# A change to a kernel

A Trainium2 kernel in raw Bass. Each change is traced through the code before it is run; then its result is given, and at the end why.

## The inputs

From the reference program:

~~~python
kernel_name = 'mk_xattn_seq_d1_seqx_r4_8824ba'
_drawn_inputs = setup_inputs
def setup_inputs(seed: int=0):
    np.random.seed(seed)
    _w = jnp.asarray
    def _rec_inputs():
        import jax
        import jax.numpy as jnp
        _rk = jax.random.key(seed)
        x = -0.000719 + 1.001 * jax.random.normal(jax.random.fold_in(_rk, 1), (8, 512, 320), jnp.float32)
        _lenS = 512 - jax.random.randint(jax.random.fold_in(_rk, 7), (8,), 0, max(1, 512 // 4) + 1, jnp.int32)
        _lenS2 = 64 - jax.random.randint(jax.random.fold_in(_rk, 8), (8,), 0, max(1, 64 // 4) + 1, jnp.int32)
        _ctx_2048P = jax.random.normal(jax.random.fold_in(_rk, 11), (8, 16, 512), jnp.float32)
        _ctx_2048c = jax.random.dirichlet(jax.random.fold_in(_rk, 511), 0.3 * jnp.ones((16,), jnp.float32), (8, 64))
        _ctx_2048t = jnp.einsum('bsk,bkd->bsd', _ctx_2048c, _ctx_2048P)
        _ctx_2048t = _ctx_2048t * jax.lax.rsqrt(jnp.mean(jnp.square(_ctx_2048t)) + 1e-12) * 0.953939
        ctx_2048 = 0.00257118 + 0.99863 * (_ctx_2048t + 0.3 * jax.random.normal(jax.random.fold_in(_rk, 611), (8, 64, 512), jnp.float32))
        fside_S_0 = jax.random.uniform(jax.random.fold_in(_rk, 12), (512,), jnp.float32, 0.0, 0.999706)
        return (x, ctx_2048, fside_S_0)
    x, ctx_2048, fside_S_0 = _rec_inputs()
    def _L0_xattn_setup():
        import jax, jax.numpy as jnp
        import numpy as np
        HEADS = 20
        NUM_TOKENS = 4
        IP_SCALE = 1.0
        SEM_SCALE = 0.5
        RESCALE = 1.0
        EPS = 1e-12
        def _l2norm(x, axis=-1):
            n = jnp.sqrt(jnp.sum(x * x, axis=axis, keepdims=True))
            return x / jnp.maximum(n, EPS)
        key = jax.random.key(seed)
        ks = jax.random.split(key, 10)
        B, S, C = (2, 256, 320)
        T, E = (81, 512)
        inp = {'hidden_states': jax.random.normal(ks[0], (B, S, C), jnp.float32), 'encoder_hidden_states': jax.random.normal(ks[1], (B, T, E), jnp.float32), 'spatial_mask': jax.random.uniform(ks[2], (S,), jnp.float32), 'W_q': jax.random.normal(ks[3], (C, C), jnp.float32) * C ** (-0.5), 'W_k': jax.random.normal(ks[4], (E, C), jnp.float32) * E ** (-0.5), 'W_v': jax.random.normal(ks[5], (E, C), jnp.float32) * E ** (-0.5), 'W_k_ip': jax.random.normal(ks[6], (E, C), jnp.float32) * E ** (-0.5), 'W_v_ip': jax.random.normal(ks[7], (E, C), jnp.float32) * E ** (-0.5), 'W_out': jax.random.normal(ks[8], (C, C), jnp.float32) * C ** (-0.5), 'b_out': jnp.zeros((C,), jnp.float32)}
        return inp
    _L0_xattn_all = _L0_xattn_setup()
    _L0_xattn_in = {k: v for k, v in _L0_xattn_all.items() if k in ('W_q', 'W_k', 'W_v', 'W_k_ip', 'W_v_ip', 'W_out', 'b_out')}
    del _L0_xattn_all
    return {'x': x, 'ctx_2048': ctx_2048, 'fside_S_0': fside_S_0, 'L0_xattn_W_q': _L0_xattn_in['W_q'], 'L0_xattn_W_k': _L0_xattn_in['W_k'], 'L0_xattn_W_v': _L0_xattn_in['W_v'], 'L0_xattn_W_k_ip': _L0_xattn_in['W_k_ip'], 'L0_xattn_W_v_ip': _L0_xattn_in['W_v_ip'], 'L0_xattn_W_out': _L0_xattn_in['W_out'], 'L0_xattn_b_out': _L0_xattn_in['b_out']}
def setup_inputs(seed=0):
    import zlib
    import numpy as np
    out = dict(_drawn_inputs(seed))
    spreads = {'L0_xattn_b_out': (0.0, 0.1)}
    factors = {}
    for name, (base, spread) in spreads.items():
        noise = np.random.default_rng([zlib.crc32(name.encode()), seed]).standard_normal(out[name].shape)
        drawn = base * np.exp(spread * noise) if base else spread * noise
        out[name] = jnp.asarray(drawn.astype(out[name].dtype))
    for name, factor in factors.items():
        out[name] = (out[name] * factor).astype(out[name].dtype)
    return out
~~~

## The kernel

This version passes the check below. Parts that the changes do not touch are left out, as marked.

~~~python
import math
from contextlib import ExitStack
import concourse.bass as bass
from concourse import mybir
F32 = mybir.dt.float32
F32R = mybir.dt.float32r
ALU = mybir.AluOpType
ACT = mybir.ActivationFunctionType
AX_X = mybir.AxisListType.X
P = 128
HEADS = 20
NIP = 4
SEM_SCALE = 0.5
EPS = 1e-12
GROUP = 4
DMA = 16
def xattn_kernel(nc, x, ctx_tokens, ip_mask, w_q, w_k, w_v, w_k_ip, w_v_ip, w_out, b_out, out):
    B, S, C = x.shape
    _, TOK, E = ctx_tokens.shape
    T = TOK - NIP
    D = C // HEADS
    SCALE = D ** -0.5
    TILES = S // P
    HALVES = TILES // 2
    HALF = 2 * P
# ... lines 26 to 28 left out
    EC = E // P
    QC = -(-C // P)
    QROWS = [min(P, C - P * m) for m in range(QC)]
    PAIRS = B // 2
    NDIF = NIP - 1
    TABW = T + NDIF + D + 1
    FINW = NDIF + D + 1
    ALL_UNITS, ALL_TILES, ALL_HALVES = B * UNITS, B * TILES, B * HALVES
    XRING, YRING, SRING, ARING = 5, TILES, TILES, TILES
    ERING, TRING = 5, 4
    SLEAD, LEAD, TLEAD = 4, 3, 2
    HPC = P // D
# ... lines 41 to 46 left out
    PLAIN = len(POST) - 2
# ... lines 48 to 50 left out
    with es:
# ... lines 52 to 55 left out
        def sem(name):
            return es.enter_context(nc.semaphore(name))
        place_ctx = sb("place_ctx", [P, PAIRS * E])
        place_w = sb("place_w", [P, 4 * EC * C])
        place_ctxT = sb("place_ctxT", [P, 2 * EC * B * TOK])
# ... lines 61 to 68 left out
        ctx_nat = place_ctx[:].rearrange("p (q e) -> p q e", q=PAIRS)
        ip_nat = sb("ip_nat", [B * NIP, E])
        wk, wv, wkip, wvip = (
            place_w[:, EC * C * n:EC * C * (n + 1)].rearrange("p (c n) -> p c n", c=EC) for n in range(4))
        wq_nat = place_wq[:].rearrange("p (c n) -> p c n", c=QC)
        wq_hi = sb("wq_hi", [P, QC, C], F32R)
        wq_lo = sb("wq_lo", [P, QC, C], F32R)
        wq_pair = sb("wq_pair", [P, QC, P], F32R)
        wo = sb("wo", [P, QC, C])
        wo_parts = sb("wo_parts", [P, 2, 2, C], F32R)
        mask_sb = sb("mask_sb", [P, TILES])
        x_nat = sb("x_nat", [P, XRING, 2, C])
        ident = sb("ident", [P, P])
# ... lines 82 to 89 stand in the diff
        ip_ss = sb("ip_ss", [B * NIP, 1])
        ip_ssc = sb("ip_ssc", [B * NIP, 1])
        ip_rn = sb("ip_rn", [B * NIP, 1])
        ktok = sb("ktok", [P, 2, GROUPS, B * TOK], F32R)
        g_sb = sb("g_sb", [P, PAIRS, TOK])
        v_sb = again(place_ctx, PAIRS, C)
        vip_bd = again(place_ctx, QC, B + B * HPC * NDIF)
        u_sb = again(place_w, 5, C)
        u_nat = again(place_ctxT, B, C)
        u_all = sb("u_all", [P, B, 2, C], F32R)
        wv_hi, wv_lo, wk_hi, wk_lo = (
            u_all[:].rearrange("p b s c -> p (b s c)")[:, EC * C * n:EC * C * (n + 1)].rearrange("p (c n) -> p c n", c=EC)
            for n in range(4))
        km = sb("km", [P, 2, GROUPS, 2, GROUP * TOK], F32R)
        ctx_hi = km[:, 1].rearrange("p g s t -> p (g s t)")[:, 0:EC * B * TOK].rearrange("p (c t) -> p c t", c=EC)
        ctx_lo = sb("ctx_lo", [P, EC, B * TOK], F32R)
# ... lines 106 to 134 left out
        y_sb = again(place_w, YRING, C)
# ... lines 136 to 140 left out
        mi_ps = pb("mi_ps", [P, 2, 512])
        BANKS = [sc_ps[:, 0, :], sc_ps[:, 1, :], et_ps[:, 0, :], et_ps[:, 1, :], gv_ps[:, 0, :], gv_ps[:, 1, :]]
        in_ctx, in_wk, in_wq, in_wv = [sem(f"in_ctx{q}") for q in range(PAIRS)], sem("in_wk"), sem("in_wq"), sem("in_wv")
        in_wkip, in_wvip, in_wo, in_ip = sem("in_wkip"), sem("in_wvip"), sem("in_wo"), sem("in_ip")
        in_mask = sem("in_mask")
        in_x = [sem(f"in_x{n}") for n in range(XRING)]
        y_stored = [sem(f"y_stored{n}") for n in range(YRING)]
        consts_step, ident_made, consts_made, zeros_made = (
# ... lines 149 to 156 stand in the diff
        wo_hi_made, wo_lo_made, u_lo_made = sem("wo_hi_made"), sem("wo_lo_made"), sem("u_lo_made")
        u_hi_made = sem("u_hi_made")
        ctx_hi_made, ctx_lo_made = sem("ctx_hi_made"), sem("ctx_lo_made")
        wv_hi_made, wv_lo_made, wk_hi_made, wk_lo_made = sem("wv_hi_made"), sem("wv_lo_made"), sem("wk_hi_made"), sem("wk_lo_made")
        u_copied, wq_hi_made, wq_lo_made = sem("u_copied"), sem("wq_hi_made"), sem("wq_lo_made")
        wq_pair_made = sem("wq_pair_made")
        u_shared, u_placed = sem("u_shared"), [sem(f"u_placed{b}") for b in range(B)]
        xT_done, xT_hi, xT_lo = sem("xT_done"), sem("xT_hi"), sem("xT_lo")
        q_done, q_hi, q_lo = sem("q_done"), sem("q_hi"), sem("q_lo")
        q_copied, q_part, q_split, q_rested = sem("q_copied"), sem("q_part"), sem("q_split"), sem("q_rested")
        last_q_copied, last_q_part, last_q_split = sem("last_q_copied"), sem("last_q_part"), sem("last_q_split")
        ip_dif_made, ip_last_made = sem("ip_dif_made"), sem("ip_last_made")
        pool_turn = sem("pool_turn")
        km_made, tab_made = sem("km_made"), sem("tab_made")
        scores_done, max_done, exp_done = sem("scores_done"), sem("max_done"), sem("exp_done")
        eT_done, eT_copied = sem("eT_done"), sem("eT_copied")
        gv_done, quad_done, fin_copied = sem("gv_done"), sem("quad_done"), sem("fin_copied")
        guard_made, quadc_made, rsum_made = sem("guard_made"), sem("quadc_made"), sem("rsum_made")
# ... lines 175 to 184 left out
        LAST_ATTN, LAST_IP, LAST_OUT = BANKS[0], BANKS[1][:, 0:P], BANKS[2][:, 0:C]
# ... lines 186 to 205 left out
        HALF_UNITS = UNITS // HALVES
        MISC = {}
        for h in range(ALL_HALVES):
            if h + 1 < ALL_HALVES:
                for n, hu in enumerate((0, 3, 5)):
                    MISC[HALF_UNITS * h + hu] = ("q", n, h + 1)
            if h + 2 < ALL_HALVES:
                for n, hu in enumerate((7, 8)):
                    MISC[HALF_UNITS * h + hu] = ("x", n, h + 2)
        for t in range(0, SINGLE, 2):
            at = HALF_UNITS * (t // 2 + 1) + 9
            MISC[at], MISC[at + 2] = ("at", 0, t), ("o", 0, t)
            at += 5 if t + 2 < SINGLE else 3
# ... lines 219 to 224 stand in the diff
        MISC_ORDER += [misc_task(u) for u in range(ALL_UNITS + UNITS) if misc_task(u)[0]]
        def misc_bank(task):
            return MISC_ORDER.index(task) % 2
        def attn_parts(t):
            if t == ALL_TILES - 2:
                return xh[:].rearrange("p c t -> p (c t)")[:, HALF:HALF + QC * P], u_all[:, 0].rearrange("p s c -> p (s c)")[:, 0:QC * P]
            return attnT[:], attnT_low[:]
        def bank_released(task):
            at = MISC_ORDER.index(task) - 2
            if at < 0:
                return None
# ... lines 236 to 262 stand in the diff
            for half in range(1, XRING):
                sp.dma_start(x_nat[:, half], x_half(half)).then_inc(in_x[half], DMA)
            def place_u(b):
                for m in range(2):
                    r, blk = 24 * (b % 4) + (B if b < 4 else 0), 2 * m + b // 4
                    sp.dma_start(u_nat[64 + 24 * m:88 + 24 * m, b], u_sb[r:r + 24, blk]).then_inc(u_placed[b], DMA)
                sp.dma_start(u_nat[112:124, b], u_sb[B + 12 * b:B + 12 * b + 12, 4]).then_inc(u_placed[b], DMA)
                for m in range(QC):
                    sp.dma_start(u_nat[124 + m:125 + m, b], u_sb[b:b + 1, 2 * m]).then_inc(u_placed[b], DMA)
            sp.wait_ge(u_copied, 5)
            place_u(0)
            sp.dma_start(u_nat[0:64], w_out[2 * P:C, :].unsqueeze(1).to_broadcast([64, B, C])).then_inc(u_shared, DMA)
            sp.dma_start(u_nat[127:128], b_out.rearrange("(a b c) -> a b c", a=1, b=1).to_broadcast([1, B, C])).then_inc(u_shared, DMA)
            for t in range(ALL_TILES):
                sp.wait_ge(y_made, t + 1)
                sp.dma_start(out_t[t], y_sb[:, t % YRING]).then_inc(y_stored[t % YRING], DMA)
# ... lines 279 to 286 left out
        def _(pool):
# ... lines 288 to 321 left out
            def tab_step(b, n):
                r, pair = n % 2, b // 2
                src = 64 * (b % 2)
                rows = slice(64 * r, 64 * r + T)
# ... lines 326 to 337 left out
            g.tensor_copy(wq_pair[:, :, 64:P], wq_lo[:, :, 2 * P:C]).then_inc(wq_pair_made, 1)
            g.memset(fused[:, :, :, NDIF:NIP], 0.0).then_inc(consts_made, 1)
            pool.wait_ge(zeros_made, 6)
            pool.wait_ge(g_copied, 2)
            for n in range(GV_STEPS):
                if n == 4:
                    pool.wait_ge(v_copied, 1)
                tab_step(0, n)
            for c in range(GROUPS):
                pool.wait_ge(k_hi, 2 * c + 2)
                pool.wait_ge(k_lo, 2 * c + 2)
                km_step(0, c)
            pool.wait_ge(in_mask, DMA)
            g.tensor_copy(mixed[:, :, MASK_COL:ONE_COL], mask_sb[:].unsqueeze(2).to_broadcast([P, ARING, QC])).then_inc(consts_made, 1)
            g.memset(mixed[:, :, ONE_COL:ONE_COL + 1], 1.0).then_inc(consts_made, 1)
            def builds(t, part):
                b, s = divmod(t, TILES)
                if b + 1 >= B:
# ... lines 356 to 361 stand in the diff
                    pool.wait_ge(gv_done, UNITS * b)
                for c in ((0,), (1,), (2,), (3,), (4,), (), (), ())[k]:
                    km_step(b + 1, c)
                if k == 5:
                    pool.wait_ge(fused_made, t // 2)
# ... lines 367 to 445 left out
                if g > SINGLE // 2:
                    weigh(g - 1)
                fuse(g)
                centre(g)
            normalize(PLAIN)
# ... lines 451 to 456 stand in the diff
                ps = mi_ps[:, misc_bank(("x", n, half)), :]
                if n == 0:
                    nc.scalar.copy(xh[:, 0:2, :], ps.rearrange("p (c t) -> p c t", c=2)).then_inc(xT_hi, 1)
                else:
                    nc.scalar.copy(xh[0:64, 2, :], ps[64:P, 0:HALF]).then_inc(xT_hi, 1)
            def copy_q(half, m):
# ... lines 463 to 465 left out
                nc.scalar.copy(q_full[:, m, :], mi_ps[:, misc_bank(("q", m, half)), 0:HALF]).then_inc(q_copied, 1)
            def copy_last_q(half):
# ... lines 468 to 470 left out
                nc.scalar.copy(q_last[:], mi_ps[:, misc_bank(("q", QC - 1, half)), 0:HALF]).then_inc(last_q_copied, 1)
            def q_high(half, m):
                act.wait_ge(q_done, QC * half + m + 1)
                ps = mi_ps[:, misc_bank(("q", m, half)), :]
                for a in range(QROWS[m] // 64):
                    last = nc.scalar.copy(qs[0:64, half % 2, 2 * m + a, :], ps[64 * a:64 * a + 64, 0:HALF])
                last.then_inc(q_hi, 1)
            def exps(u):
                slot, bank = u % ERING, u % 2
                act.wait_ge(max_done, u + 1)
                for j in range(GROUP):
                    last = nc.scalar.activation(e_sb[:, slot, TOK * j:TOK * j + T], sc_ps[:, bank, TOK * j:TOK * j + T],
                                                ACT.Exp, bias=negmax[:, slot, j:j + 1])
                last.then_inc(exp_done, 1)
            def copy_fin(u):
# ... lines 486 to 488 left out
                nc.scalar.copy(fin[:, t % TILES, GROUP * c:GROUP * c + GROUP, :], ps[:, :, T:TABW]).then_inc(fin_copied, 1)
            def attn_high(t):
                act.wait_ge(attnT_done, t + 1)
                nc.scalar.copy(attn_parts(t)[0], mi_ps[:, misc_bank(("at", 0, t)), 0:QC * P]).then_inc(attnT_hi, 1)
            def copy_eT(u):
# ... lines 494 to 543 stand in the diff
                norm, ip = post_at(u, 3), post_at(u, 5)
                if 0 <= u - 2 < ALL_UNITS:
                    copy_fin(u - 2)
                kind, m, index = misc_task(u - 1)
                if kind == "x":
                    x_hi(index, m)
                if kind == "q" and m < QC - 1:
                    copy_q(index, m)
                if kind == "q" and m == QC - 1:
                    copy_last_q(index)
                if kind == "at" and index < ALL_TILES - 2:
# ... lines 555 to 595 left out
        def _(dve):
# ... lines 597 to 607 left out
            def q_low(half, m):
                dve.wait_ge(q_hi, q_lo_at(m, half)[1])
                ps = mi_ps[:, misc_bank(("q", m, half)), :]
                if m < QC - 1:
                    for a in range(2):
                        c = 2 * m + a
                        last = v.tensor_tensor(qs[64:P, half % 2, c, :], ps[64 * a:64 * a + 64, 0:HALF],
                                               qs[0:64, half % 2, c, :].bitcast(F32), ALU.subtract)
                else:
                    c = GROUPS - 1
                    v.tensor_tensor(q_rest[64:P], ps[0:64, 0:HALF], qs[0:64, half % 2, c, :].bitcast(F32),
                                    ALU.subtract).then_inc(q_rested, 1)
                    dve.wait_ge(q_rested, half + 1)
                    last = v.tensor_tensor(qs[64:P, half % 2, c, :], ps[64:P, 0:HALF], q_rest[64:P], ALU.add)
                last.then_inc(q_lo, 1)
            def maxima(u):
                t, c = divmod(u, GROUPS)
                dve.wait_ge(scores_done, u + 1)
                ps = sc_ps[:, u % 2, 0:GROUP * TOK].rearrange("p (h t) -> p h t", t=TOK)
                v.tensor_copy(sip[:, t % SRING, GROUP * c:GROUP * c + GROUP, :], ps[:, :, T:T + NDIF])
                v.tensor_reduce(negmax[:, u % ERING, :], ps[:, :, 0:T], AX_X, ALU.max, negate=True).then_inc(max_done, 1)
            def quadratic(u):
                t, c = divmod(u, GROUPS)
                dve.wait_ge(gv_done, u + 1)
                for j in range(GROUP):
                    h = GROUP * c + j
                    last = v.tensor_tensor_reduce(
                        out=junk[:, u % 2, j, 0:T], in0=gv_ps[:, u % 2, TABW * j:TABW * j + T],
                        in1=e_sb[:, u % ERING, TOK * j:TOK * j + T], scale=1.0, scalar=0.0,
                        op0=ALU.mult, op1=ALU.add, accum_out=quad[:, t % TILES, h:h + 1])
                last.then_inc(quad_done, 1)
            dve.wait_ge(in_ip, DMA)
            v.tensor_tensor_reduce(out=ip_sq[:], in0=ip_nat[:], in1=ip_nat[:], scale=1.0, scalar=0.0,
# ... lines 641 to 662 stand in the diff
            dve.wait_ge(wk_hi_made, 1)
            v.tensor_tensor(wk_lo, wk, wk_hi.bitcast(F32), ALU.subtract).then_inc(wk_lo_made, 1)
            dve.wait_ge(wq_hi_made, 1)
            v.tensor_tensor(wq_lo[:], wq_nat, wq_hi[:].bitcast(F32), ALU.subtract).then_inc(wq_lo_made, 1)
            dve.wait_ge(pre_g, 1)
            for r in range(2):
# ... lines 669 to 681 stand in the diff
                        dve.wait_ge(k_hi, 2 * c + 2)
                        v.scalar_tensor_tensor(out=ktok[64 * half:64 * half + 64, 1, c, :],
# ... lines 684 to 706 stand in the diff
            def attnT_lows(t):
                dve.wait_ge(attnT_hi, t + 1)
                high, low = attn_parts(t)
                v.tensor_tensor(low, mi_ps[:, misc_bank(("at", 0, t)), 0:QC * P], high.bitcast(F32), ALU.subtract).then_inc(attnT_lo, 1)
            def add_residual(product, t):
                dve.wait_ge(out_done, t + 1)
                if t >= YRING:
                    dve.wait_ge(y_stored[t % YRING], DMA * (t // YRING))
                v.tensor_tensor(y_sb[:, t % YRING], product, x_nat[:, t // 2 % XRING, t % 2], ALU.add).then_inc(y_made, 1)
            def slot(u):
# ... lines 717 to 739 left out
                kind, m, index = misc_task(u - 2)
                if kind == "o":
                    add_residual(mi_ps[:, misc_bank(("o", 0, index)), 0:C], index)
                kind, m, index = misc_task(u - 1)
                if kind == "x" and m == 1:
# ... lines 745 to 750 left out
                if kind == "x" and m == 0:
                    x_low(index, m)
                b = u_batch(u - 1)
                if b is not None:
                    dve.wait_ge(u_hi_made, b + 1)
                    v.tensor_tensor(u_all[0:OUT_ROWS, b, 1], u_nat[0:OUT_ROWS, b], u_all[0:OUT_ROWS, b, 0].bitcast(F32),
                                    ALU.subtract).then_inc(u_lo_made, 1)
                if kind == "at" and index < ALL_TILES - 2:
                    attnT_lows(index)
            def clamp(g):
                t = POST[g][0]
                dve.wait_ge(fin_copied, GROUPS * (t + 1))
                ssum = fin[:, ring(g), :, FINW - 1]
                v.scalar_tensor_tensor(out=guard[:, ring(g)], in0=ssum, scalar=EPS * EPS, in1=ssum,
                                       op0=ALU.mult, op1=ALU.mult).then_inc(guard_made, 1)
# ... lines 766 to 768 left out
            def centre(g):
                tiles, steps = ring(g), 3 * (g - PLAIN)
                dve.wait_ge(rnorm_made, g + 1)
                v.tensor_tensor(semn[:, tiles], fin[:, tiles, :, 0:NDIF],
                                rnorm[:, tiles].unsqueeze(3).to_broadcast([P, 1, HEADS, NDIF]), ALU.mult).then_inc(end_step, 1)
                dve.wait_ge(end_step, steps + 1)
                v.tensor_tensor(fused[:, tiles, :, 0:NDIF], semn[:, tiles], sip[:, tiles], ALU.add).then_inc(end_step, 1)
                dve.wait_ge(end_step, steps + 2)
# ... lines 777 to 812 left out
        def _(pe):
            mm, tr = nc.tensor.matmul, nc.tensor.transpose
            def x_transposes(half, n):
# ... lines 816 to 822 left out
                for t in range(2):
                    if n == 0:
                        for c in range(2):
                            last = tr(ps[:, HALF * c + P * t:HALF * c + P * t + P], x_nat[:, slot, t, P * c:P * c + P], ident[:])
                    else:
                        last = tr(ps[:, P * t:P * t + P], x_nat[:, slot, t, C - P:C], ident[:])
                last.then_inc(xT_done, 1)
            def q_project(half, m):
                if m == 0:
                    pe.wait_ge(xT_lo, 2 * half + 2)
                before = bank_released(("q", m, half))
                if before:
                    pe.wait_ge(*before)
                ps = mi_ps[:, misc_bank(("q", m, half)), 0:HALF]
                cols = slice(P * m, P * m + QROWS[m])
                low = [(ps[0:QROWS[m]], wq_hi[:, c, cols], xl[:, c, :]) for c in range(2)]
                if m < QC - 1:
                    steps = [(ps, wq_hi[:, c, cols], xh[:, c, :]) for c in range(3)] + low
                    steps += [(ps, wq_lo[:, c, cols], xh[:, c, :]) for c in range(3)]
                else:
                    both = [(ps, wq_pair[:, c, :], xh[:, c, :]) for c in range(3)]
                    steps = both[:1] + low + both[1:]
                for n, (to, w, xx) in enumerate(steps):
                    last = mm(to, w, xx, start=n == 0, stop=n == len(steps) - 1)
                last.then_inc(q_done, 1)
            def scores(u):
                t, c = divmod(u, GROUPS)
                half, parity = t // 2, u // UNITS % 2
                if u >= 2:
                    pe.wait_ge(exp_done, u - 1)
                if t % TILES == 0:
                    pe.wait_ge(km_made, KM_STEPS * (u // UNITS) + c + 1)
                if t % 2 == 0 and c % 2 == 0:
                    if half == 0:
                        pe.wait_ge(q_lo, c // 2 + 1)
                    elif c < GROUPS - 1:
                        pe.wait_ge(*q_split_at(c // 2, half))
                    else:
                        pe.wait_ge(last_q_split, half)
                q = qs[:, half % 2, c, P * (t % 2):P * (t % 2) + P]
                for part in range(2):
                    last = mm(sc_ps[:, u % 2, 0:GROUP * TOK], q, km[:, parity, c, part, :], start=part == 0, stop=part == 1)
                last.then_inc(scores_done, 1)
            def e_transposes(u):
# ... lines 867 to 869 left out
                for r in range(2):
                    last = tr(et_ps[:, u % 2, P * r:P * r + P], e_sb[:, u % ERING, P * r:P * r + P], ident[:])
                last.then_inc(eT_done, 1)
            def table_products(u):
# ... lines 874 to 879 left out
                for r in range(2):
                    h = GROUP * c + 2 * r
                    last = mm(gv_ps[:, u % 2, 2 * TABW * r:2 * TABW * r + 2 * TABW], eT[:, u % TRING, P * r:P * r + P],
                              tab[:, b % 2, h:h + 2, :].rearrange("p h w -> p (h w)"), start=True, stop=True)
                last.then_inc(gv_done, 1)
            def attn_transposes(t):
# ... lines 886 to 891 left out
                for c in range(QC):
                    last = tr(ps[:, P * c:P * c + P], mixed[:, t % ARING, P * c:P * c + P], ident[:])
                last.then_inc(attnT_done, 1)
            def out_steps(b, high, low):
                steps = [(high[:, P * c:P * c + P], wo_parts[:, n, c, :]) for c in range(2) for n in range(2)]
# ... lines 897 to 901 left out
            def out_project(t, part):
# ... lines 903 to 908 left out
                steps = out_steps(t // TILES, *attn_parts(t))
                for n in (range(5) if part == 0 else range(5, len(steps))):
                    last = mm(ps, steps[n][0], steps[n][1], start=n == 0, stop=n == len(steps) - 1)
                if part == 1:
                    last.then_inc(out_done, 1)
            def last_attn_transposes():
                pe.wait_ge(attn_made, len(POST))
                for c in range(2):
                    last = tr(LAST_ATTN[:, P * c:P * c + P], mixed[:, (ALL_TILES - 1) % ARING, P * c:P * c + P], ident[:])
                last.then_inc(last_done, 1)
            def last_products():
                steps = out_steps(B - 1, last_attnT, last_attnT_low)
                pe.wait_ge(last_hi, 1)
                for k in range(4):
                    mm(LAST_OUT, steps[k][0], steps[k][1], start=k == 0, stop=False)
                pe.wait_ge(pip_made, len(POST))
                tr(LAST_IP, mixed[:, (ALL_TILES - 1) % ARING, 2 * P:3 * P], ident[:]).then_inc(last_done, 1)
                pe.wait_ge(last_lo, 1)
                for k in range(4, 6):
# ... lines 928 to 975 stand in the diff
                         for c in range(EC)]
                for n, (ww, cc) in enumerate(steps):
                    mm(ps[:, :, 0:T], ww, cc, start=n == 0, stop=n == len(steps) - 1)
                for c in range(EC):
# ... lines 980 to 1019 stand in the diff
                if u + TLEAD < ALL_UNITS:
                    e_transposes(u + TLEAD)
                if u + SLEAD < ALL_UNITS:
                    scores(u + SLEAD)
                kind, n, index = misc_task(u)
                if (kind, n) == ("x", 0):
                    x_transposes(index, 0)
                kind, n, index = misc_task(u - 1)
                if kind == "o":
                    if index == 0:
                        pe.wait_ge(wo_lo_made, 1)
# ... lines 1031 to 1033 left out
                kind, n, index = misc_task(u)
                early = (kind, n) == ("x", 1) or u >= ALL_UNITS - 4
                if early and u < ALL_UNITS:
                    table_products(u)
                if (kind, n) == ("x", 1):
# ... lines 1039 to 1044 stand in the diff
                    if index == 0:
                        pe.wait_ge(wo_lo_made, 1)
                    out_project(index, 0)
                if not early and u < ALL_UNITS:
                    table_products(u)
# ... lines 1050 to 1071 left out
~~~

## The check

Each version is built for the chip and then run in the instruction-level simulator with its race detector on. The run must end, and the outputs must be finite and agree with the reference within bounds. A version can fail by a data race, a semaphore race, a deadlock, NaN or inf, wrong values, a read of memory that it has not written, or a refusal by the build. The simulator fills memory that was never written with NaN and refuses most reads of bytes that still belong to an earlier tile.

## Change 1, to the kernel above

~~~diff
--- before.py
+++ after.py
@@ -82,8 +82,7 @@
         head_of_row = sb("head_of_row", [P, HPC])
         group_mask = sb("group_mask", [P, GROUP])
         neg_half = sb("neg_half", [P, HEADS])
-        ctxT, ctxM = (
-            place_ctxT[:, EC * B * TOK * n:EC * B * TOK * (n + 1)].rearrange("p (c t) -> p c t", c=EC) for n in range(2))
+        ctxT = place_ctxT[:, 0:EC * B * TOK].rearrange("p (c t) -> p c t", c=EC)
         ipn = sb("ipn", [B * NIP, E])
         ip_dif = sb("ip_dif", [P, EC, B, NIP])
         ip_sq = sb("ip_sq", [B * NIP, E])
@@ -149,8 +148,7 @@
             sem("consts_step"), sem("ident_made"), sem("consts_made"), sem("zeros_made"))
         pre_ctxT, pre_k, pre_v, pre_ipn, pre_g, pre_vip, pre_u = (
             sem(f"pre_{n}") for n in ("ctxT", "k", "v", "ipn", "g", "vip", "u"))
-        ctxT_act, ctxT_dve, ctxM_text, ctxM_made = (
-            sem("ctxT_act"), sem("ctxT_dve"), sem("ctxM_text"), sem("ctxM_made"))
+        ctxT_made, ip_cols_made = sem("ctxT_made"), sem("ip_cols_made")
         ip_step, ip_rn_made, ipn_made = sem("ip_step"), sem("ip_rn_made"), sem("ipn_made")
         k_hi, k_lo, v_copied, g_copied, vip_made = (
             sem("k_hi"), sem("k_lo"), sem("v_copied"), sem("g_copied"), sem("vip_made"))
@@ -219,6 +217,10 @@
             MISC[at], MISC[at + 2] = ("at", 0, t + 1), ("o", 0, t + 1)
         for t, at, after in zip(range(SINGLE, ALL_TILES - 1), (5, 8, 9), (2, 2, 3)):
             MISC[ALL_UNITS - HALF_UNITS + at], MISC[ALL_UNITS - HALF_UNITS + at + after] = ("at", 0, t), ("o", 0, t)
+        VIP_AT, U_AT, U0_AT = 1, (4, 6, 9, 11, 12), 16
+        MISC[VIP_AT] = ("vip", 0, 0)
+        for n, at in enumerate(U_AT):
+            MISC[at] = ("u", n, 0)
         def misc_task(u):
             return MISC.get(u, ("", 0, 0))
         MISC_ORDER = [("x", 0, 0), ("x", 1, 0), ("q", 0, 0), ("q", 1, 0), ("q", 2, 0), ("v", 0, 0), ("x", 0, 1), ("x", 1, 1)]
@@ -236,27 +238,28 @@
             kind, n, index = MISC_ORDER[at]
             by_pool = kind == "q" and index > 0 and n < QC - 1
             return {"x": (xT_lo, 2 * index + n + 1), "q": q_copied_at(n, index) if by_pool else q_lo_at(n, index), "v": (v_copied, PAIRS),
+                    "vip": (vip_made, QC), "u": (u_copied, n + 1),
                     "at": (attnT_lo, index + 1), "o": (y_made, index + 1)}[kind]
-        K_BANKS, U_BANKS = (5, 4, 3), (3, 4, 5, 3, 4)
+        K_BANKS = (5, 4, 3)
         def u_batch(u):
+            if u == U0_AT:
+                return 0
             b, s = divmod(u, UNITS)
-            return b if s == 12 and b < B else None
+            return b if s == 12 and 0 < b < B else None
         block = es.enter_context(nc.Block())
         @block.sync
         def _(sp):
             for q in range(PAIRS):
                 sp.dma_start(ctx_nat[:, q, :], ctx_tokens.rearrange("(q b) t e -> q (b t) e", b=2)[q]).then_inc(in_ctx[q], DMA)
-                if q == 0:
-                    sp.dma_start(ip_nat[:], ctx_tokens[:, T:TOK, :]).then_inc(in_ip, DMA)
             sp.dma_start(x_nat[:, 0], x_half(0)).then_inc(in_x[0], DMA)
             sp.dma_start(wv, w_v.rearrange("(c p) n -> p c n", p=P)).then_inc(in_wv, DMA)
             sp.dma_start(wk, w_k.rearrange("(c p) n -> p c n", p=P)).then_inc(in_wk, DMA)
-            sp.dma_start(wkip, w_k_ip.rearrange("(c p) n -> p c n", p=P)).then_inc(in_wkip, DMA)
             def load_square(nat, w, loaded, copies):
                 sp.dma_start(nat[:, 0:QC - 1], w[0:2 * P, :].rearrange("(c p) n -> p c n", p=P)).then_inc(loaded, DMA)
                 for row in copies:
                     sp.dma_start(nat[row:row + 64, QC - 1], w[2 * P:C, :]).then_inc(loaded, DMA)
             load_square(wq_nat, w_q, in_wq, (0, 64))
+            sp.dma_start(wkip, w_k_ip.rearrange("(c p) n -> p c n", p=P)).then_inc(in_wkip, DMA)
             sp.dma_start(wvip, w_v_ip.rearrange("(c p) n -> p c n", p=P)).then_inc(in_wvip, DMA)
             load_square(wo, w_out, in_wo, (0,))
             sp.dma_start(mask_sb[:], ip_mask.rearrange("(t p) -> p t", p=P)).then_inc(in_mask, DMA)
@@ -356,6 +359,8 @@
                     return
                 k = 2 * s + part
                 if k == 0 and b == 0:
+                    pool.wait_ge(pre_v, PAIRS)
+                if k == 7 and b == 0:
                     pool.wait_ge(v_copied, PAIRS)
                 if k == 0 and b > 0:
                     pool.wait_ge(scores_done, UNITS * b)
@@ -451,6 +456,7 @@
             normalize(PLAIN + 1)
         @block.scalar
         def _(act):
+            act.dma_start(ip_nat[:], ctx_tokens[:, T:TOK, :]).then_inc(in_ip, DMA)
             nc.scalar.preload_act_table_set("natural_log_exp_and_others")
             def x_hi(half, n):
                 act.wait_ge(xT_done, 2 * half + n + 1)
@@ -494,50 +500,41 @@
                 act.wait_ge(eT_done, u + 1)
                 nc.scalar.copy(eT[:, u % TRING, :], et_ps[:, u % 2, 0:2 * P]).then_inc(eT_copied, 1)
             for q in range(PAIRS):
-                if q % 2 == 0:
-                    act.wait_ge(pre_ctxT, q + 1)
-                    nc.scalar.copy(ctxT[:, :, P * q:P * q + P],
-                                   BANKS[q].rearrange("p (c t) -> p c t", c=EC)).then_inc(ctxT_act, 1)
-                else:
-                    act.wait_ge(ctxT_dve, q // 2 + 1)
-                nc.scalar.copy(ctxM[:, :, P * q:P * q + P].rearrange("p c (b t) -> p c b t", t=TOK)[:, :, :, 0:T],
-                               BANKS[q].rearrange("p (c b t) -> p c b t", b=2, t=TOK)[:, :, :, 0:T]).then_inc(ctxM_text, 1)
+                act.wait_ge(ctxT_made, q + 1)
+                nc.scalar.copy(ctx_hi[:, :, P * q:P * q + P],
+                               BANKS[q].rearrange("p (c t) -> p c t", c=EC)).then_inc(ctx_hi_made, 1)
             x_hi(0, 0)
             x_hi(0, 1)
-            act.wait_ge(ctxT_act, 2)
-            act.wait_ge(ctxT_dve, 2)
-            nc.scalar.copy(ctx_hi, ctxT).then_inc(ctx_hi_made, 1)
             act.wait_ge(in_wv, DMA)
             nc.scalar.copy(wv_hi, wv).then_inc(wv_hi_made, 1)
             act.wait_ge(in_wk, DMA)
             nc.scalar.copy(wk_hi, wk).then_inc(wk_hi_made, 1)
             act.wait_ge(in_wq, 3 * DMA)
             nc.scalar.copy(wq_hi[:], wq_nat).then_inc(wq_hi_made, 1)
-            act.wait_ge(in_wo, 2 * DMA)
-            nc.scalar.copy(wo_parts[:, 0], wo[:, 0:2]).then_inc(wo_hi_made, 1)
             for q in range(PAIRS - 1):
                 act.wait_ge(pre_v, q + 1)
                 nc.scalar.copy(v_sb[:, q, :], BANKS[q][:, 0:C]).then_inc(v_copied, 1)
-            for m in range(QC):
+            def k_high(m):
                 act.wait_ge(pre_k, m + 1)
                 for a in range(QROWS[m] // 64):
                     for half in range(2):
                         nc.scalar.activation(ktok[64 * half:64 * half + 64, 0, 2 * m + a, :],
                                              BANKS[K_BANKS[m]][64 * a:64 * a + 64, :], ACT.Copy, scale=SCALE).then_inc(k_hi, 1)
-                if m > 0:
-                    q_high(0, m - 1)
-            q_high(0, 2)
+            k_high(0)
+            q_high(0, 0)
+            act.wait_ge(in_wo, 2 * DMA)
+            nc.scalar.copy(wo_parts[:, 0], wo[:, 0:2]).then_inc(wo_hi_made, 1)
+            k_high(1)
+            q_high(0, 1)
             exps(0)
             exps(1)
+            k_high(2)
+            q_high(0, 2)
             act.wait_ge(pre_v, PAIRS)
             nc.scalar.copy(v_sb[:, PAIRS - 1, :], mi_ps[:, 1, 0:C]).then_inc(v_copied, 1)
             x_hi(1, 0)
             x_hi(1, 1)
             copy_eT(0)
-            for n in range(5):
-                rows = 96 + B * (n % 2 == 0)
-                act.wait_ge(pre_u, n + 1)
-                nc.scalar.copy(u_sb[0:rows, n], BANKS[U_BANKS[n]][0:rows, 0:C]).then_inc(u_copied, 1)
             exps(2)
             copy_eT(1)
             def slot(u):
@@ -641,22 +638,29 @@
                                    op0=ALU.mult, op1=ALU.add, accum_out=ip_ss[:]).then_inc(ip_step, 1)
             dve.wait_ge(ip_step, 1)
             v.tensor_scalar(ip_ssc[:], ip_ss[:], EPS * EPS, None, ALU.max).then_inc(ip_step, 1)
-            for q in (1, 3):
+            for q in range(PAIRS):
                 dve.wait_ge(pre_ctxT, q + 1)
-                v.tensor_copy(ctxT[:, :, P * q:P * q + P], BANKS[q].rearrange("p (c t) -> p c t", c=EC)).then_inc(ctxT_dve, 1)
+                v.tensor_copy(ctxT[:, :, P * q:P * q + P], BANKS[q].rearrange("p (c t) -> p c t", c=EC)).then_inc(ctxT_made, 1)
                 if q == 1:
                     dve.wait_ge(ip_rn_made, 1)
                     v.tensor_scalar(ipn[:], ip_nat[:], ip_rn[:], SEM_SCALE, ALU.mult, ALU.mult).then_inc(ipn_made, 1)
+            by_batch = ctxT.rearrange("p c (b t) -> p c b t", t=TOK)
+            dve.wait_ge(ctxT_made, PAIRS)
+            v.tensor_tensor(ip_dif[:, :, :, 0:NDIF], by_batch[:, :, :, T:T + NDIF],
+                            by_batch[:, :, :, TOK - 1:TOK].to_broadcast([P, EC, B, NDIF]), ALU.subtract).then_inc(ip_dif_made, 1)
+            v.tensor_copy(ip_dif[:, :, :, NDIF:NIP], by_batch[:, :, :, TOK - 1:TOK]).then_inc(ip_dif_made, 1)
             dve.wait_ge(pre_ipn, 1)
-            ip_cols = ctxM.rearrange("p c (b t) -> p (c b) t", t=TOK)
+            dve.wait_ge(ip_dif_made, 2)
+            ip_cols = ctxT.rearrange("p c (b t) -> p (c b) t", t=TOK)
             ip_ps = BANKS[5][:, 0:EC * B * NIP].rearrange("p (c n) -> p c n", n=NIP)
             v.tensor_copy(ip_cols[:, :, TOK - 1:TOK], ip_ps[:, :, NDIF:NIP]).then_inc(ip_last_made, 1)
             dve.wait_ge(ip_last_made, 1)
             v.tensor_tensor(ip_cols[:, :, T:TOK - 1], ip_ps[:, :, 0:NDIF],
-                            ip_cols[:, :, TOK - 1:TOK].to_broadcast([P, EC * B, NDIF]), ALU.subtract).then_inc(ctxM_made, 1)
+                            ip_cols[:, :, TOK - 1:TOK].to_broadcast([P, EC * B, NDIF]), ALU.subtract).then_inc(ip_cols_made, 1)
             x_low(0, 0)
             x_low(0, 1)
-            dve.wait_ge(ctx_hi_made, 1)
+            dve.wait_ge(ctx_hi_made, PAIRS)
+            dve.wait_ge(ip_cols_made, 1)
             v.tensor_tensor(ctx_lo[:], ctxT, ctx_hi.bitcast(F32), ALU.subtract).then_inc(ctx_lo_made, 1)
             dve.wait_ge(wv_hi_made, 1)
             v.tensor_tensor(wv_lo, wv, wv_hi.bitcast(F32), ALU.subtract).then_inc(wv_lo_made, 1)
@@ -669,13 +673,7 @@
                 v.tensor_copy(g_sb[64 * r:64 * r + 64],
                               BANKS[4][64 * r:64 * r + 64, :].rearrange("p (q t) -> p q t", q=PAIRS)[:, :, 64 * r:64 * r + 64]
                               ).then_inc(g_copied, 1)
-            by_batch = ctxT.rearrange("p c (b t) -> p c b t", t=TOK)
-            v.tensor_tensor(ip_dif[:, :, :, 0:NDIF], by_batch[:, :, :, T:T + NDIF],
-                            by_batch[:, :, :, TOK - 1:TOK].to_broadcast([P, EC, B, NDIF]), ALU.subtract)
-            v.tensor_copy(ip_dif[:, :, :, NDIF:NIP], by_batch[:, :, :, TOK - 1:TOK]).then_inc(ip_dif_made, 1)
-            dve.wait_ge(wo_hi_made, 1)
-            v.tensor_tensor(wo_parts[:, 1], wo[:, 0:2], wo_parts[:, 0].bitcast(F32), ALU.subtract).then_inc(wo_lo_made, 1)
-            for m in range(QC):
+            def k_low(m):
                 for a in range(QROWS[m] // 64):
                     for half in range(2):
                         c = 2 * m + a
@@ -684,23 +682,32 @@
                                                in0=BANKS[K_BANKS[m]][64 * a:64 * a + 64, :], scalar=SCALE,
                                                in1=ktok[64 * half:64 * half + 64, 0, c, :].bitcast(F32),
                                                op0=ALU.mult, op1=ALU.subtract).then_inc(k_lo, 1)
-                if m == 1:
-                    q_low(0, 0)
+            def spread_vip():
+                dve.wait_ge(pre_vip, 1)
+                bank = mi_ps[:, misc_bank(("vip", 0, 0)), :]
+                for m in range(QC):
+                    hp, rows = QROWS[m] // D, QROWS[m]
+                    vip = bank[0:rows, 32 * m:32 * m + 32].rearrange("p (b n) -> p b n", n=NIP)
+                    v.tensor_copy(vip_bd[0:rows, m, 0:B].unsqueeze(2), vip[:, :, NDIF:NIP])
+                    v.tensor_tensor(
+                        vip_bd[0:rows, m, B:B + B * hp * NDIF].rearrange("p (b h n) -> p b h n", h=hp, n=NDIF),
+                        vip[:, :, 0:NDIF].unsqueeze(2).to_broadcast([rows, B, hp, NDIF]),
+                        head_of_row[0:rows, 0:hp].unsqueeze(1).unsqueeze(3).to_broadcast([rows, B, hp, NDIF]),
+                        ALU.mult).then_inc(vip_made, 1)
+            def copy_u(n):
+                rows = 96 + B * (n % 2 == 0)
+                dve.wait_ge(pre_u, n + 1)
+                v.tensor_copy(u_sb[0:rows, n], mi_ps[0:rows, misc_bank(("u", n, 0)), 0:C]).then_inc(u_copied, 1)
+            k_low(0)
+            q_low(0, 0)
+            dve.wait_ge(wo_hi_made, 1)
+            v.tensor_tensor(wo_parts[:, 1], wo[:, 0:2], wo_parts[:, 0].bitcast(F32), ALU.subtract).then_inc(wo_lo_made, 1)
+            k_low(1)
+            q_low(0, 1)
             maxima(0)
-            q_low(0, 1)
             maxima(1)
+            k_low(2)
             q_low(0, 2)
-            dve.wait_ge(pre_vip, 1)
-            for m in range(QC):
-                hp = QROWS[m] // D
-                rows = QROWS[m]
-                vip = BANKS[5][0:rows, 32 * m:32 * m + 32].rearrange("p (b n) -> p b n", n=NIP)
-                v.tensor_copy(vip_bd[0:rows, m, 0:B].unsqueeze(2), vip[:, :, NDIF:NIP])
-                v.tensor_tensor(
-                    vip_bd[0:rows, m, B:B + B * hp * NDIF].rearrange("p (b h n) -> p b h n", h=hp, n=NDIF),
-                    vip[:, :, 0:NDIF].unsqueeze(2).to_broadcast([rows, B, hp, NDIF]),
-                    head_of_row[0:rows, 0:hp].unsqueeze(1).unsqueeze(3).to_broadcast([rows, B, hp, NDIF]),
-                    ALU.mult).then_inc(vip_made, 1)
             x_low(1, 0)
             x_low(1, 1)
             maxima(2)
@@ -928,48 +935,47 @@
                     mm(LAST_OUT, steps[k][0], steps[k][1], start=False, stop=False)
                 pe.wait_ge(last_hi, 2)
                 mm(LAST_OUT, last_ip[0:OUT_ROWS], u_nat[0:OUT_ROWS, B - 1], start=False, stop=True).then_inc(out_done, 1)
+            def idle_products(n):
+                for _ in range(n):
+                    tr(BANKS[4][:, 0:P], ident[:], ident[:])
             pe.wait_ge(ident_made, 1)
+            idle_products(9)
             for q in range(PAIRS):
                 pe.wait_ge(in_ctx[q], DMA)
                 for c in range(EC):
                     last = tr(BANKS[q][:, P * c:P * c + P], ctx_nat[:, q, P * c:P * c + P], ident[:])
                 last.then_inc(pre_ctxT, 1)
+                idle_products((3, 2, 2, 1)[q])
             pe.wait_ge(ipn_made, 1)
             for c in range(EC):
                 last = tr(BANKS[5][:, 32 * c:32 * c + 32], ipn[:, P * c:P * c + P], ident[0:B * NIP, 0:B * NIP])
             last.then_inc(pre_ipn, 1)
             x_transposes(0, 0)
             x_transposes(0, 1)
-            pe.wait_ge(ctxM_made, 1)
+            pe.wait_ge(ip_cols_made, 1)
             for q in range(PAIRS):
-                pe.wait_ge(ctxM_text, q + 1)
                 for c in range(EC):
-                    last = mm(BANKS[4][:, P * q:P * q + P], ctxT[:, c, P * q:P * q + P], ctxM[:, c, P * q:P * q + P],
+                    last = mm(BANKS[4][:, P * q:P * q + P], ctxT[:, c, P * q:P * q + P], ctxT[:, c, P * q:P * q + P],
                               start=c == 0, stop=c == EC - 1)
             last.then_inc(pre_g, 1)
+            pe.wait_ge(ctx_hi_made, PAIRS)
             pe.wait_ge(wv_hi_made, 1)
-            def v_product(q, bank):
+            def v_steps(q, bank, part):
                 tokens = slice(P * q, P * q + P)
-                steps = [(cc[:, c, tokens], ww[:, c, :]) for cc, ww in ((ctx_hi, wv_hi), (ctx_lo, wv_hi), (ctx_hi, wv_lo))
-                         for c in range(EC)]
-                for n, (cc, ww) in enumerate(steps):
-                    if q == 0 and n == EC:
-                        pe.wait_ge(ctx_lo_made, 1)
-                    if q == 0 and n == 2 * EC:
-                        pe.wait_ge(wv_lo_made, 1)
-                    last = mm(bank[:, 0:C], cc, ww, start=n == 0, stop=n == len(steps) - 1)
-                last.then_inc(pre_v, 1)
-            for q in range(PAIRS - 1):
-                v_product(q, BANKS[q])
-            pe.wait_ge(wk_lo_made, 1)
-            pe.wait_ge(ip_dif_made, 1)
-            pe.wait_ge(in_wkip, DMA)
+                cc, ww = ((ctx_hi, wv_hi), (ctx_lo, wv_hi), (ctx_hi, wv_lo))[part]
+                for c in range(EC):
+                    last = mm(bank[:, 0:C], cc[:, c, tokens], ww[:, c, :], start=part == c == 0, stop=part == 2 and c == EC - 1)
+                if part == 2:
+                    last.then_inc(pre_v, 1)
+            for part in range(3):
+                if part == 1:
+                    pe.wait_ge(ctx_lo_made, 1)
+                if part == 2:
+                    pe.wait_ge(wv_lo_made, 1)
+                for q in range(PAIRS - 1):
+                    v_steps(q, BANKS[q], part)
             text_hi, text_lo = (cc.rearrange("p c (b t) -> p c b t", t=TOK)[:, :, :, 0:T] for cc in (ctx_hi, ctx_lo[:]))
-            for m in range(QC):
-                if m == 1:
-                    pe.wait_ge(g_copied, 2)
-                if m == 2:
-                    pe.wait_ge(v_copied, PAIRS - 1)
+            def k_product(m):
                 ps = BANKS[K_BANKS[m]][0:QROWS[m], :].rearrange("p (b t) -> p b t", t=TOK)
                 cols = slice(P * m, P * m + QROWS[m])
                 steps = [(ww[:, c, cols], cc[:, c]) for ww, cc in ((wk_hi, text_hi), (wk_lo, text_hi), (wk_hi, text_lo))
@@ -980,40 +986,50 @@
                     last = mm(ps[:, :, T:TOK], wkip[:, c, P * m:P * m + QROWS[m]], ip_dif[:, c],
                               start=c == 0, stop=c == EC - 1)
                 last.then_inc(pre_k, 1)
-                if m == 0:
-                    pe.wait_ge(wq_lo_made, 1)
-                if m == QC - 1:
-                    pe.wait_ge(wq_pair_made, 2)
-                q_project(0, m)
+            def vip_product():
+                pe.wait_ge(in_wvip, DMA)
+                pe.wait_ge(*bank_released(("vip", 0, 0)))
+                bank = mi_ps[:, misc_bank(("vip", 0, 0)), :]
+                for m in range(QC):
+                    for c in range(EC):
+                        last = mm(bank[0:QROWS[m], 32 * m:32 * m + 32].rearrange("p (b n) -> p b n", n=NIP),
+                                  wvip[:, c, P * m:P * m + QROWS[m]], ip_dif[:, c], start=c == 0, stop=c == EC - 1)
+                last.then_inc(pre_vip, 1)
+            def u_product(n):
+                m, part = (n // 2, n % 2) if n < 4 else (2, 0)
+                if n == 0:
+                    pe.wait_ge(vip_made, QC)
+                    pe.wait_ge(in_wo, 2 * DMA)
+                pe.wait_ge(*bank_released(("u", n, 0)))
+                rows = 96 + B * (part == 0)
+                first = 0 if part == 0 else 96 + B
+                mm(mi_ps[0:rows, misc_bank(("u", n, 0)), 0:C], vip_bd[0:QROWS[m], m, first:first + rows], wo[0:QROWS[m], m, :],
+                   start=True, stop=True).then_inc(pre_u, 1)
+            pe.wait_ge(wk_lo_made, 1)
+            pe.wait_ge(ip_dif_made, 2)
+            pe.wait_ge(in_wkip, DMA)
+            k_product(0)
+            pe.wait_ge(wq_lo_made, 1)
+            q_project(0, 0)
+            pe.wait_ge(g_copied, 2)
+            k_product(1)
+            q_project(0, 1)
+            pe.wait_ge(v_copied, 2)
             scores(0)
             scores(1)
-            pe.wait_ge(in_wvip, DMA)
-            pe.wait_ge(k_lo, 4)
-            for m in range(QC):
-                for c in range(EC):
-                    last = mm(BANKS[5][0:QROWS[m], 32 * m:32 * m + 32].rearrange("p (b n) -> p b n", n=NIP),
-                              wvip[:, c, P * m:P * m + QROWS[m]], ip_dif[:, c], start=c == 0, stop=c == EC - 1)
-            last.then_inc(pre_vip, 1)
+            k_product(2)
+            pe.wait_ge(wq_pair_made, 2)
+            q_project(0, 2)
             pe.wait_ge(q_lo, 2)
-            v_product(PAIRS - 1, mi_ps[:, 1, :])
+            for part in range(3):
+                v_steps(PAIRS - 1, mi_ps[:, 1, :], part)
             x_transposes(1, 0)
             x_transposes(1, 1)
             pe.wait_ge(zeros_made, 6)
+            pe.wait_ge(v_copied, 3)
             e_transposes(0)
-            pe.wait_ge(vip_made, QC)
-            pe.wait_ge(in_wo, 2 * DMA)
+            scores(2)
             pe.wait_ge(k_lo, 2 * GROUPS)
-            for n in range(5):
-                m, part = (n // 2, n % 2) if n < 4 else (2, 0)
-                if n > 2:
-                    pe.wait_ge(u_copied, n - 2)
-                rows = 96 + B * (part == 0)
-                first = 0 if part == 0 else 96 + B
-                mm(BANKS[U_BANKS[n]][0:rows, 0:C], vip_bd[0:QROWS[m], m, first:first + rows], wo[0:QROWS[m], m, :],
-                   start=True, stop=True).then_inc(pre_u, 1)
-                if n == 2:
-                    scores(2)
-            pe.wait_ge(u_copied, 5)
             e_transposes(1)
             scores(3)
             def slot(u):
@@ -1039,6 +1055,10 @@
                     x_transposes(index, 1)
                 if kind == "q":
                     q_project(index, n)
+                if kind == "vip":
+                    vip_product()
+                if kind == "u":
+                    u_product(n)
                 if kind == "at":
                     attn_transposes(index)
                 if kind == "o":
~~~

### Trace

1. The hunks, in order.
- `ctxM` is removed; `ctxT` stays.
- Semaphores `ctxT_made` and `ip_cols_made` replace the four old ctx ones.
- `MISC` gains "vip" at 1 and "u" at 4, 6, 9, 11, 12; `U0_AT` = 16.
- `bank_released` gains "vip" and "u"; `u_batch` moves batch 0 from u = 12 to 16.
- SP: the `ip_nat` load leaves; `wkip` is loaded after `wq_nat`.
- Pool `builds`: waits `pre_v` at k = 0 and `v_copied` at k = 7.
- ACT issues the `ip_nat` DMA.
- ACT copies `ctx_hi` from `BANKS[q]`; `k_high` is reordered; the `u_sb` copies leave.
- DVE copies all of `ctxT`, builds `ip_dif` earlier, and writes the ip columns into `ctxT`.
- DVE defines `k_low`, `spread_vip`, `copy_u`; the inline vip loop goes.
- PE: `idle_products` into `BANKS[4]`, G from `ctxT` twice, `v_steps`, `k_product`.
- PE: `vip_product` and `u_product` into `mi_ps`, called from `slot`.

2. Sizes. C = 320, D = 16, QC = 3, EC = 4, PAIRS = 4, TILES = 4, T = 60. `quad` has 20 heads in groups of 4, so GROUPS = 5, UNITS = 20, HALF_UNITS = 10. The old `s == 12 and b < B` fits units of 20.

3. Do the new `MISC` keys collide? For h = 0: q at 0, 3, 5 and x at 7, 8. For h = 1: q at 10, 13, 15 and x at 17, 18. The first "at" is 10·1 + 9 = 19. Keys 1, 4, 6, 9, 11, 12 are free. `MISC_ORDER` continues from index 8: q0 (8), vip (9), q1 (10), u0 (11), q2 (12), u1 (13), x0 (14), x1 (15), u2 (16), q0 of half 2 (17), u3 (18), u4 (19).

4. Who increments `vip_made` after the change? Before it, the DVE prologue loop did so three times. That loop is removed. The only remaining increment is `.then_inc(vip_made, 1)` inside `def spread_vip()`. The added DVE prologue calls `k_low`, `q_low` and `maxima`, and never `spread_vip`.

5. Could a left-out line call it? The names `spread_vip` and `copy_u` are new in this diff, so any call would have to be an added line. The added DVE lines end with `k_low(2)` in the hunk that covers old lines 684 to 706; the next hunk starts at old line 928, in the PE block. The DVE `slot` (lines 716 to 759) is not touched, so it holds no "vip" or "u" branch that names these functions. The offsets confirm that no hunk is missing: the hunk at −684/+682 grows by 32 − 23 = 9, which turns −2 into +7, and the next header is −928/+935, also +7. Neither function is ever called, and `vip_made` stays at 0.

6. Who increments `u_copied`? The ACT loop `nc.scalar.copy(u_sb[0:rows, n], ...).then_inc(u_copied, 1)` is removed. The other increment is in `copy_u`, which step 5 shows to be uncalled. `u_copied` stays at 0 too.

7. Who waits on them? PE `slot` has the added branches `if kind == "vip": vip_product()` and `if kind == "u": u_product(n)`.
- Slot 1: `vip_product` waits for the release of index 7, ("x", 1, 1), that is `xT_lo` ≥ 4, which the DVE prologue supplies. It writes bank 9 % 2 = 1.
- Slot 3: `q_project(1, 1)` is index 10, released by index 8, a `q_copied_at` count.
- Slot 4: `u_product(0)` runs `pe.wait_ge(vip_made, QC)`, which needs 3 and never sees more than 0.
PE stops there for ever. SP independently stops at `sp.wait_ge(u_copied, 5)`, before `place_u(0)` and before every store of `out_t`. ACT then starves on `eT_done` and DVE on `gv_done`. This holds on every schedule.

8. Could the build refuse first? The ACT DMA is float32 to float32 with no cast; the Trainium skill, "DMA: Bandwidth & Descriptors", states that a DMA issued from ACT is a hardware-generated one like SP's, and a plain copy is allowed there. The identity transpose writes 128 fp32 columns within one bank. The `vip_product` outputs span columns 0 to 96, in one bank. `u_product` outputs 104 or 96 rows by 320 columns. `ctx_hi[:, :, P*q:P*q+P]` is [128, 4, 128], as is the rearranged bank. No printed operand is illegal.

9. Is there a race on the ctx banks before slot 4? DVE reads `BANKS[q]` after `pre_ctxT` q + 1; ACT reads after `ctxT_made` q + 1, so the two reads are serial. PE rewrites `BANKS[0..2]` in `v_steps` after `pe.wait_ge(ctx_hi_made, PAIRS)`, which covers both readers. `BANKS[3]` is rewritten later still, in `k_product(2)`.

10. The in-place ip columns. `ip_dif` reads them after `ctxT_made` ≥ 4; the overwrite follows `dve.wait_ge(ip_dif_made, 2)`. `ctx_lo` is read from `ctxT` after `ip_cols_made`. Its ip columns now mix normalised and raw values, which touches V rows 60 to 63 and G; `text_lo` and `tab_step` rows stop at T. The lines that use G's ip part are left out. Any effect would be on values, and the run does not reach an output.

11. `idle_products` write `BANKS[4]` before G on the same engine. The Trainium skill, "PSUM — Partial Sum Buffer", states that matmuls start and complete in program order, so these writes land first; G opens with `start=c == 0`, and no other engine reads bank 4 before `pre_g`.

12. Bank reuse in the reordered prologue.
- `k_product(0)` rewrites bank 5 after `ip_cols_made`, the last DVE read.
- `k_product(1)` into bank 4 follows `g_copied` ≥ 2.
- `scores(0)` and `scores(1)` take banks 0 and 1 after `v_copied` ≥ 2.
- `e_transposes(0)` takes bank 2 after `v_copied` ≥ 3.
- `e_transposes(1)` takes bank 3 after `k_lo` ≥ 10 (4 + 4 + 2 increments); each `k_low` step follows `k_hi`, so ACT's reads are done as well, and so are those of banks 4 and 5 before the table products.
- `q_project(0, 2)` into `mi_ps` bank 0 waits for index 2's `q_lo`.

13. Does the prologue itself cycle? `scores(0)` needs `km_made` 1 (from `k_lo` ≥ 2) and `q_lo` 1, both produced after `k_product(0)` and `q_project(0, 0)`. Pool's `km_step(0, 4)` waits for `k_lo` 10, and `k_product(2)` follows `scores(1)`, which needs only `km_made` 2. ACT runs `exps(0)` and `exps(1)` before `k_high(2)`, fed by `maxima` ahead of `k_low(2)`. The chain is acyclic.

14. Pool's `builds`: `km_step(b + 1, ...)` overwrites `km[:, 1]`, which holds `ctx_hi`. `pre_v` ≥ 4 comes after the last PE read of it, `k_product(2)` included. `vip_bd` aliases `place_ctx` with `v_sb`, but it is never written here. The body of `tab_step` is left out, so the k = 7 wait cannot be checked against it.

15. Weighing. The printed prologue accesses close on named waits, and no operand is refused. The certain fault is the pair of semaphores with no increment: `vip_made` blocks PE at slot 4 and `u_copied` blocks SP. A race through left-out lines, or a builder check, is only possible. The forecast is a deadlock.

Verdict before the run: it deadlocks (chance of passing: 2 in 100).

### Result

The version deadlocked.

~~~text
DeadlockException: Deadlock detected!
simulate(): machine quiescent with 38 timeline(s) still parked — deadlock:
  core 0 I-1235: parked on SemWait { wait: SyncWait { sync_type: semaphore, id: 186, ant_name: Some("eT_done"), wait_mode: sem_ge_imm, wait_value: Some(8), wait_reg: None }, receive_overhead_ns: 8 }
  core 0 I-302: parked on SemWait { wait: SyncWait { sync_type: semaphore, id: 175, ant_name: Some("last_q_copied"), wait_mode: sem_ge_imm, wait_value: Some(1), wait_reg: None }, receive_overhead_ns: 35 }
[cut]
~~~

## Trying a fix

Steps 4 to 7 found this fault. `eT_done` 8 and `last_q_copied` 1 both need PE slot 5, and PE stops in slot 4 at `vip_made` 3. The DVE `slot` must call `spread_vip` and `copy_u` one slot after PE, like `x_low`.

~~~diff
--- before.py
+++ after.py
@@ -758,4 +758,8 @@
                 if kind == "x" and m == 0:
                     x_low(index, m)
+                if kind == "vip":
+                    spread_vip()
+                if kind == "u":
+                    copy_u(m)
                 b = u_batch(u - 1)
                 if b is not None:
~~~

DVE slot 2 raises `vip_made` to 3 before PE slot 4 asks for it. Slots 5, 7, 10, 12 and 13 raise `u_copied` to 5, each before the PE slot that reuses that bank, and ahead of batch 0 at 16. No new cycle shows in the printed waits. The remaining risk is a second fault in the moved code or the unprinted aliases of `place_w` and `place_ctx`. Chance of passing: 80 in 100.

The patched version passed the check.

The pass confirms that the added calls release the waits and that the aliases of `place_w` and `place_ctx` hold no second fault the check can see; the patched version was not run on a chip. It cures the fault: the calls write `vip_bd` and `u_sb` as well as raising the counts. It gives up no part of the change and adds no wait beyond those of the change's own helpers. By the printed code, the calls could also stand after the `u_lo_made` subtraction in the same DVE `slot`.

## Why change 1 failed

The rule comes from the code: a `wait_ge` passes only if emitted instructions raise its semaphore to the count, and a helper that is defined but never called emits none. Before the change, inline prologue loops on DVE and ACT emitted those increments on every run.

A chip would hang too (not run): the Trainium skill, "Debugging Trainium Hangs", lists unsatisfiable semaphore waits as a cause of hangs.

The trace in hindsight. Step 5 decided it: both functions are new names with no added call; step 7 placed PE's stop at slot 4. The second missing increment (step 6) is mended by the same patch.

Step 10 is false where it says that the mixed ip columns of `ctx_lo` touch G: `ctx_lo` does not feed G, which is built from `ctxT` twice.

Step 2 inferred GROUPS and UNITS, whose defining lines are left out; steps 13 and 14 rested on the unseen `km_step` and `tab_step` bodies. The build refused nothing (step 8). The patched version's simulator pass closes the doubts of steps 10 and 14 for the check only.

To carry over. When a change moves semaphore increments from inline code into new helper functions, find a call site for each helper on its engine and count the increments actually emitted against every wait on that semaphore.
